# A change to a kernel

A Trainium2 kernel in raw Bass. Each change is traced through the code before it is run; then its result is given, and at the end why.

## The inputs

From the reference program:

~~~python
kernel_name = 'mk_adj_preln_d2_adj_256_a7e1ba'
~~~

The reference program's inputs, by name, type and shape:

~~~text
x: float32 [8, 2048, 256]
adj: int32 [2048, 2048]
L0_gnn_Wq: float32 [256, 256]
L0_gnn_bq: float32 [256]
L0_gnn_Wk: float32 [256, 256]
L0_gnn_bk: float32 [256]
L0_gnn_Wv: float32 [256, 256]
L0_gnn_bv: float32 [256]
L0_gnn_Wo: float32 [256, 256]
L0_gnn_bo: float32 [256]
L0_gnn_gamma: float32 [256]
L0_gnn_beta: float32 [256]
L1_gnn_W: float32 [256, 256]
L1_gnn_a: float32 [128]
~~~

## The kernel

This version passes the check below. Parts that the changes do not touch are left out, as marked.

~~~python
import math
import concourse.bass as bass
from concourse import mybir
from contextlib import ExitStack
ALU = mybir.AluOpType
ACT = mybir.ActivationFunctionType
AX_X = mybir.AxisListType.X
F32 = mybir.dt.float32
F16 = mybir.dt.float16
I32 = mybir.dt.int32
U8 = mybir.dt.uint8
RMAX = bass.bass_isa.ReduceOp.max
P = 128
IW = 512
CHUNK = 256
CLIP = 10.0
EPS = 1e-5
ALPHA = 0.2
LAG = 2
EBUF = 8
def spread(ap, n):
    p, m = ap.shape
    return ap.rearrange("p (a m) -> p a m", a=1).broadcast_to([p, n, m])
def layer0(nc, x, adjT, wqT, bq, wkT, bk, wvT, bv, bv_cols, woT, bo, gamma, beta, x1):
    B, N, F = x.shape
    NT = N // P
    KT = F // P
    D = F // 4
    PAIRS = F // (2 * D)
    IB = N // IW
    NCH = N // CHUNK
    JC = CHUNK // P
    assert PAIRS == KT == 2 and 2 * D == P and JC == 2 and NT % EBUF == 0
    LO, HI = math.exp(-CLIP), math.exp(CLIP)
    G_TR, G_V, G_QK, G_WO = KT * NT // 4, NT // 2, 2 * IB, NT // 2
    G_FIRST = G_TR + G_QK + G_V
    G_B = G_QK + G_TR + G_WO + G_QK + G_V
    T_IB, T_PR, T_B = NT, IB * NT, PAIRS * IB * NT
    C_IB, C_PR, C_B = NCH, IB * NCH, PAIRS * IB * NCH
    S_K, S_Q = 8 * 16, 4 * 16
    with ExitStack() as ctx_:
        def sb(name, shape, dt):
            return ctx_.enter_context(nc.sbuf_tensor(name, shape, dt))
        def sem(name):
            return ctx_.enter_context(nc.semaphore(name))
# ... lines 46 to 60 left out
        bq_c, bk_c = sb("a_bq", [P, PAIRS], F32), sb("a_bk", [P, PAIRS], F32)
        bv_r, bo_r = sb("a_bv", [P, F], F32), sb("a_bo", [P, F], F32)
        gamma_r, beta_r = sb("a_gamma", [P, F], F32), sb("a_beta", [P, F], F32)
        both = sb("a_both", [P, 2, IW], F32)
        h_sum = sb("a_h_sum", [P, KT, NCH], F32)
        v_sum = sb("a_v_sum", [P, PAIRS, NCH], F32)
        bv_c, bv_lo = sb("a_bv_c", [P, PAIRS], F32), sb("a_bv_lo", [P, PAIRS], F32)
        minus_lo = sb("a_minus_lo", [P, 1], F32)
        lo_sum = sb("a_lo_sum", [P, 1], F32)
        rz = sb("a_rz", [P, 2, IW], F32)
        ident = sb("a_ident", [P, P], F32)
        ones = sb("a_ones", [P, D], F32)
        half_neg = sb("a_half", [P, NT], F32)
        stats = sb("a_stats", [P, NT, 6], F32)
        var_eps = sb("a_var", [P, NT], F32)
        mv_x, mv_o = sb("a_mv_x", [P, NT, 2], F32), sb("a_mv_o", [P, NT, 2], F32)
        rstd_x, shift_x = sb("a_rstd_x", [P, NT], F32), sb("a_shift_x", [P, NT], F32)
        rstd_r, shift_r = sb("a_rstd_r", [P, NT], F32), sb("a_shift_r", [P, NT], F32)
        rstd_o = sb("a_rstd_o", [P, NT], F32)
        sc = ctx_.enter_context(nc.psum_tensor("a_sc", [P, 4, IW], F32))
        num = ctx_.enter_context(nc.psum_tensor("a_num", [P, 2, IW], F32))
        den = ctx_.enter_context(nc.psum_tensor("a_den", [P, 2, IW], F32))
# ... lines 83 to 85 left out
        const_ready = sem("a_const_ready")
# ... lines 87 to 92 left out
        pool_step = sem("a_pool_step")
        rstd_ready = sem("a_rstd_ready")
# ... lines 95 to 104 left out
        exp_ready = sem("a_exp_ready")
        cut = sem("a_cut")
        p_ready = sem("a_p_ready")
        both_ready = sem("a_both_ready")
        den_made = sem("a_den_made")
# ... lines 110 to 112 left out
        bv_scaled = sem("a_bv_scaled")
        p_used = sem("a_p_used")
        ln_ready = sem("a_ln_ready")
        rz_ready = sem("a_rz_ready")
        chunk_free = sem("a_chunk_free")
        ctx_added = sem("a_ctx_added")
        ctx_done = sem("a_ctx_done")
# ... lines 120 to 122 left out
        def stage(t):
            return e[:, 2 * (t % 2):2 * (t % 2) + 2, :, :].rearrange("p a b n -> p (a b n)").bitcast(I32)
        def rows_of(dram, b):
            return dram[bass.ds(b, 1), :, :].rearrange("a (t p) f -> p (a t) f", p=P)
        def g_qk1(b):
            return b * G_B + G_FIRST
        def g_tr_next(b):
            return b * G_B + G_FIRST + G_QK
        def g_wo(b, nxt):
            return b * G_B + G_FIRST + G_QK + (G_TR if nxt else 0)
        def g_qk_next(b):
            return b * G_B + G_FIRST + G_QK + G_TR + G_WO
        def g_v_next(b):
            return b * G_B + G_FIRST + G_QK + G_TR + G_WO + G_QK
        @block.sync
        def _(sp):
            sp.dma_start(h[:], rows_of(x, 0)).then_inc(x_in, 16)
            for w, src in ((wq, wqT), (wk, wkT), (wv, wvT), (wo, woT)):
                sp.dma_start(w[:], src.rearrange("(k p) n -> p k n", p=P)).then_inc(weights_in, 16)
            for c, src in ((bq_c, bq), (bk_c, bk), (bv_c, bv_cols)):
                sp.dma_start(c[:], src).then_inc(weights_in, 16)
            for r, src in ((bv_r, bv), (bo_r, bo), (gamma_r, gamma), (beta_r, beta)):
                sp.dma_start(r[:], src.rearrange("(a n) -> a n", a=1).broadcast_to([P, F])).then_inc(weights_in, 16)
            for t in range(NT):
                if t >= 2:
                    sp.wait_ge(mask_built, t - 1)
                sp.dma_start(stage(t), adjT[t * P:(t + 1) * P, :]).then_inc(adj_in[t % 2], 16)
            def stack(g):
                sp.wait_ge(group_free, g + 4 + IB)
                for hd in range(2):
                    mine = slice(hd * D, (hd + 1) * D)
                    for dst, src in ((kh_st, k_hi), (kl_st, k_lo)):
                        sp.dma_start(dst[0:D, hd, :], src[mine, :]).then_inc(k_stacked, 16)
                        sp.dma_start(dst[D:P, hd, :], src[mine, :]).then_inc(k_stacked, 16)
                sp.wait_ge(group_free, g + 4 + 2 * IB)
                for hd in range(2):
                    mine = slice(hd * D, (hd + 1) * D)
                    sp.dma_start(q_st[0:D, hd, :], q_hi[mine, :]).then_inc(q_stacked, 16)
                    sp.dma_start(q_st[D:P, hd, :], q_lo[mine, :]).then_inc(q_stacked, 16)
            def batch(b, nxt):
                sp.dma_start(xr[:], rows_of(x, b)).then_inc(xr_in, 16)
                if nxt:
                    sp.dma_start(h[:], rows_of(x, b + 1)).then_inc(x_in, 16)
                stack(g_qk1(b))
                if nxt:
                    stack(g_qk_next(b))
                sp.wait_ge(out_ready, b + 1)
                sp.dma_start(rows_of(x1, b), o[:]).then_inc(x1_stored, 16)
            sp.sem_inc(x1_stored, 16)
            stack(G_TR)
            with sp.Fori(0, B - 1) as b:
                batch(b, True)
            batch(B - 1, False)
            sp.wait_ge(x1_stored, 16 * (B + 1))
        @block.gpsimd
        def _(pool):
            pool.memset(ident[:], 0.0).then_inc(pool_step, 1)
            pool.memset(ones[:], 1.0).then_inc(const_ready, 1)
            pool.memset(minus_lo[:], -LO).then_inc(const_ready, 1)
            pool.memset(lo_sum[:], CHUNK * LO).then_inc(const_ready, 1)
            pool.memset(half_neg[:], -0.5).then_inc(pool_step, 1)
            pool.wait_ge(pool_step, 2)
            pool.affine_select(out=ident[:], in_=ident[:], compare_op=ALU.not_equal, fill=1.0, base=0,
                               pattern=[[-1, P]], channel_multiplier=1).then_inc(const_ready, 1)
            pool.wait_ge(weights_in, 176)
            def make_rstd(k, mv, rstd):
                pool.wait_ge(mv_ready, k + 1)
                pool.sem_inc(waited, 1)
                nc.gpsimd.tensor_scalar(var_eps[:], mv[:, :, 1], EPS, None, ALU.add).then_inc(pool_step, 1)
                pool.wait_ge(pool_step, k + 3)
                nc.gpsimd.tensor_tensor(rstd[:], var_eps[:], half_neg[:], ALU.pow).then_inc(rstd_ready, 1)
            def batch(b, nxt):
                if nxt:
                    make_rstd(2 * b + 1, mv_x, rstd_x)
                pool.wait_ge(o_ready, (b + 1) * NT)
                nc.gpsimd.tensor_tensor(o[:], o[:], spread(bo_r[:], NT), ALU.add).then_inc(bias_added, 1)
                nc.gpsimd.tensor_tensor(xr[:], xr[:], spread(beta_r[:], NT), ALU.add).then_inc(bias_added, 1)
                make_rstd(2 * b + (2 if nxt else 1), mv_o, rstd_o)
            make_rstd(0, mv_x, rstd_x)
            with pool.Fori(0, B - 1) as b:
                batch(b, True)
            batch(B - 1, False)
        @block.scalar
        def _(act):
            nc.scalar.preload_act_table_set("natural_log_exp_and_others")
            def make_h(t):
                nc.scalar.activation(h[:, t, :], h[:, t, :], ACT.Relu, bias=shift_x[:, t:t + 1],
                                     scale=rstd_x[:, t:t + 1]).then_inc(h_ready, 1)
            def make_o(t):
                nc.scalar.activation(o[:, t, :], xr[:, t, :], ACT.Relu, bias=shift_r[:, t:t + 1],
                                     scale=rstd_r[:, t:t + 1]).then_inc(o_ready, 1)
            def high_halves(first, pr):
                for g in range(G_QK):
                    to, bias = ((k_hi, bk_c), (q_hi, bq_c))[g // IB]
                    act.wait_ge(group_ready, first + g + 1)
                    nc.scalar.activation(to[:, (g % IB) * IW:(g % IB + 1) * IW], sc[:, g % 4, :], ACT.Identity,
                                         bias=bias[:, pr:pr + 1]).then_inc(hi_ready, 1)
            def invert(done, c):
                act.wait_ge(den_made, done + 2)
                act.wait_ge(ctx_added, done + 1)
                nc.scalar.activation(rz[:, c, :], den[:, c, :], ACT.Ln, bias=lo_sum[:]).then_inc(ln_ready, 1)
                act.wait_ge(ln_ready, done + 1)
                nc.scalar.activation(rz[:, c, :], rz[:, c, :], ACT.Exp, scale=-1.0).then_inc(rz_ready, 1)
            def cut_low(at, jt):
                slot = e[:, jt % EBUF, :, :]
                act.wait_ge(exp_ready, at + 1)
                nc.scalar.activation(slot, slot, ACT.Relu, bias=minus_lo[:]).then_inc(cut, 1)
            def scale_v_sums(b):
                act.wait_ge(v_sum_ready, b + 1)
                for pr in range(PAIRS):
                    last = nc.scalar.activation(v_sum[:, pr, :], den[:, 0, pr * NCH:(pr + 1) * NCH], ACT.Identity,
                                                bias=bv_lo[:, pr:pr + 1], scale=LO)
                last.then_inc(v_sum_made, 1)
            def attend(b, pr, nxt):
                t0, c0 = b * T_B + pr * T_PR, b * C_B + pr * C_PR
                def block_of(ib, first):
                    for jt in range(NT):
                        at = t0 + ib * T_IB + jt
                        act.wait_ge(scores_ready, at + 1)
                        act.wait_ge(p_used, at + 1)
                        if jt % JC == 0:
                            act.wait_ge(both_ready, c0 + ib * C_IB + jt // JC + 1)
                        nc.scalar.activation(e[:, jt % EBUF, :, :], sc[:, 2 * (jt % 2):2 * (jt % 2) + 2, :],
                                             ACT.Exp, scale=float(D) ** -0.5).then_inc(exp_ready, 1)
                        if not (first and jt == 0):
                            cut_low(at - 1, (jt - 1) % NT)
                        if first and pr == 1:
                            if nxt:
                                make_h(jt)
                            make_o(jt)
                        if jt % JC == 0 and not (first and jt < LAG * JC):
                            invert(c0 + ib * C_IB + jt // JC - LAG, (jt // JC) % 2)
                if pr == 1:
                    act.wait_ge(xr_in, 16 * b + 16)
                    act.wait_ge(kept, b + 1)
                    if nxt:
                        act.wait_ge(shift_ready, b + 2)
                block_of(0, True)
                with act.Fori(1, IB) as ib:
                    block_of(ib, False)
                cut_low(t0 + T_PR - 1, NT - 1)
                for c in range(LAG):
                    invert(c0 + C_PR - LAG + c, c % 2)
            def batch(b, nxt):
                attend(b, 0, nxt)
                high_halves(g_qk1(b), 1)
                act.wait_ge(x1_stored, 16 * b + 16)
                attend(b, 1, nxt)
                if nxt:
                    high_halves(g_qk_next(b), 0)
                    scale_v_sums(b + 1)
            act.wait_ge(shift_ready, 1)
            for t in range(NT):
                make_h(t)
            act.wait_ge(weights_in, 176)
            high_halves(G_TR, 0)
            act.wait_ge(const_ready, 4)
            act.wait_ge(bv_scaled, 1)
            scale_v_sums(0)
            act.wait_ge(mask_built, NT)
            with act.Fori(0, B - 1) as b:
                batch(b, True)
            batch(B - 1, False)
        @block.vector
        def _(dve):
            dve.sem_inc(group_free, 4)
            dve.sem_inc(chunk_free, 2)
            dve.sem_inc(ctx_added, 2)
            dve.sem_inc(both_ready, EBUF // JC)
            def stats_of(src, t):
                nc.vector.bn_stats(stats[:, t, :], src[:, t, :]).then_inc(stats_made, 1)
            def aggregate(k, mv):
                dve.wait_ge(stats_made, (k + 1) * NT)
                dve.sem_inc(waited, 1)
                for t in range(NT):
                    last = nc.vector.bn_aggr(mv[:, t, :], stats[:, t, :])
                last.then_inc(mv_ready, 1)
            def make_shift(k):
                dve.wait_ge(rstd_ready, k + 1)
                nc.vector.scalar_tensor_tensor(shift_x[:], mv_x[:, :, 0], -1.0, rstd_x[:], ALU.mult,
                                               ALU.mult).then_inc(shift_ready, 1)
            def keep():
                nc.vector.tensor_copy(rstd_r[:], rstd_x[:])
                nc.vector.tensor_copy(shift_r[:], shift_x[:]).then_inc(kept, 1)
            def move_hT(first):
                for g in range(G_TR):
# ... lines 309 to 311 left out
            def low_half(first, g, pr, halves):
# ... lines 313 to 315 left out
                nc.vector.scalar_tensor_tensor(lo[:, cols], sc[:, g % 4, :], bias[:, pr:pr + 1],
                                               hi[:, cols], ALU.add, ALU.subtract).then_inc(group_free, 1)
            def move_v(first, g):
                dve.wait_ge(group_ready, first + g + 1)
                nc.vector.tensor_tensor(v[:, 2 * g:2 * g + 2, :], sc[:, g % 4, :].rearrange("p (a f) -> p a f", a=2),
                                        spread(bv_r[:], 2), ALU.add).then_inc(group_free, 1)
            def sum_h(b, first):
                dve.wait_ge(group_free, first + G_TR + 4)
                nc.vector.reduce_sum(h_sum[:], hT[:].rearrange("p k (c n) -> p k c n", c=NCH),
                                     axis=AX_X).then_inc(h_summed, 1)
            def weigh(at, ib, jt):
                slot = e[:, jt % EBUF, :, :]
                dve.wait_ge(cut, at + 1)
                nc.vector.scalar_tensor_tensor(slot, slot, HI - LO, spread(mask[:, jt, bass.ds(ib * IW, IW)], 2),
                                               ALU.min, ALU.mult).then_inc(p_ready, 1)
            def add_tiles(at, done, jt):
                dve.wait_ge(p_ready, at + 1)
                dve.wait_ge(den_made, done + 1)
                nc.vector.tensor_tensor(both[:], e[:, (jt - 1) % EBUF, :, :], e[:, jt % EBUF, :, :],
                                        ALU.add).then_inc(both_ready, 1)
            def normalise(done, pr, c, cols, fresh):
                dve.wait_ge(rz_ready, done + 1)
                nc.vector.scalar_tensor_tensor(rz[:, c % 2, :], num[:, c % 2, :], v_sum[:, pr, c:c + 1],
                                               rz[:, c % 2, :], ALU.add, ALU.mult).then_inc(chunk_free, 1)
                dve.wait_ge(chunk_free, done + 3)
                if fresh:
                    nc.vector.tensor_copy(cols, rz[:, c % 2, :]).then_inc(ctx_added, 1)
                else:
                    nc.vector.tensor_tensor(cols, cols, rz[:, c % 2, :], ALU.add).then_inc(ctx_added, 1)
            def attend(b, pr, nxt):
                t0, c0 = b * T_B + pr * T_PR, b * C_B + pr * C_PR
                def block_of(ib, first):
                    for jt in range(NT):
                        if jt % JC == 0 and not (first and jt < LAG * JC):
                            c = jt // JC - LAG
                            cols = ctxT[:, pr, bass.ds((ib if c >= 0 else ib - 1) * IW, IW)]
                            normalise(c0 + ib * C_IB + c, pr, c % NCH, cols, c == 0)
                        weigh(t0 + ib * T_IB + jt, ib, jt)
                        if jt % JC == JC - 1:
                            add_tiles(t0 + ib * T_IB + jt, c0 + ib * C_IB + jt // JC, jt)
                        if first and pr == 0 and nxt:
                            if jt == 0:
                                dve.wait_ge(x_in, 16 * b + 32)
                            stats_of(h, jt)
                if pr == 0:
                    dve.wait_ge(v_sum_made, b + 1)
                block_of(0, True)
                if pr == 0 and nxt:
                    aggregate(2 * b + 1, mv_x)
                with dve.Fori(1, IB) as ib:
                    block_of(ib, False)
                for c in range(NCH - LAG, NCH):
                    normalise(c0 + C_PR - NCH + c, pr, c, ctxT[:, pr, N - IW:N], False)
                if pr == 0 and nxt:
                    make_shift(2 * b + 1)
            def centre(t):
                nc.vector.scalar_tensor_tensor(o[:, t, :], o[:, t, :], mv_o[:, t, 0:1], gamma_r[:], ALU.subtract,
                                               ALU.mult).then_inc(post_step, 1)
            def finish(t):
                return nc.vector.scalar_tensor_tensor(o[:, t, :], o[:, t, :], rstd_o[:, t:t + 1], xr[:, t, :],
                                                      ALU.mult, ALU.add)
            def batch(b, nxt):
                attend(b, 0, nxt)
                for g in range(G_QK):
                    low_half(g_qk1(b), g, 1, (2 * b + 1) * G_QK)
                attend(b, 1, nxt)
                nc.vector.drain().then_inc(ctx_done, 1)
                if nxt:
                    dve.wait_ge(h_ready, (b + 2) * NT)
                    move_hT(g_tr_next(b))
                dve.wait_ge(bias_added, 2 * b + 2)
                for g in range(G_WO):
                    dve.wait_ge(group_ready, g_wo(b, nxt) + g + 1)
                    rows = o[:, 2 * g:2 * g + 2, :]
                    nc.vector.tensor_tensor(rows, sc[:, g % 4, :].rearrange("p (a f) -> p a f", a=2), rows,
                                            ALU.add).then_inc(group_free, 1)
                    if g:
                        dve.wait_ge(group_free, g_wo(b, nxt) + g + 4)
                        stats_of(o, 2 * g - 2)
                        stats_of(o, 2 * g - 1)
                dve.wait_ge(group_free, g_wo(b, nxt) + G_WO + 4)
                stats_of(o, NT - 2)
                stats_of(o, NT - 1)
                k = 2 * b + (2 if nxt else 1)
                aggregate(k, mv_o)
                dve.wait_ge(mv_ready, k + 1)
                if nxt:
                    keep()
                    for g in range(G_QK):
                        low_half(g_qk_next(b), g, 0, (2 * b + 2) * G_QK)
                        centre(2 * g)
                        centre(2 * g + 1)
                    sum_h(b + 1, g_tr_next(b))
                    dve.wait_ge(rstd_ready, k + 1)
                    for g in range(G_V):
                        move_v(g_v_next(b), g)
                        dve.wait_ge(post_step, b * NT + 2 * g + 2)
                        finish(2 * g)
                        last = finish(2 * g + 1)
                else:
                    for t in range(NT):
                        centre(t)
                    dve.wait_ge(rstd_ready, k + 1)
                    for t in range(NT):
                        dve.wait_ge(post_step, b * NT + t + 1)
                        last = finish(t)
                last.then_inc(out_ready, 1)
            dve.wait_ge(x_in, 16)
            for t in range(NT):
                stats_of(h, t)
            aggregate(0, mv_x)
            make_shift(0)
            dve.wait_ge(shift_ready, 1)
            keep()
            for t in range(NT):
                dve.wait_ge(adj_in[t % 2], 16 * (t // 2 + 1))
                nc.vector.tensor_scalar(mask[:, t, :], stage(t), 0.0, None, ALU.not_equal).then_inc(mask_built, 1)
            dve.wait_ge(weights_in, 176)
            move_hT(0)
            for g in range(G_QK):
                low_half(G_TR, g, 0, 0)
            nc.vector.tensor_scalar(bv_lo[:], bv_c[:], CHUNK * LO, None, ALU.mult).then_inc(bv_scaled, 1)
            sum_h(0, 0)
            for g in range(G_V):
# ... lines 440 to 444 left out
        def _(pe):
            pe.wait_ge(const_ready, 4)
            pe.sem_inc(p_used, EBUF)
            pe.sem_inc(den_made, 1)
            def group(g):
                pe.wait_ge(group_free, g + 1)
            def transpose_h(first, tiles):
                for g in range(G_TR):
                    group(first + g)
                    pe.wait_ge(h_ready, tiles + 4 * (g // KT) + 4)
                    for k in range(4):
                        t = 4 * (g // KT) + k
                        last = nc.tensor.transpose(sc[:, g % 4, k * P:(k + 1) * P],
                                                   h[:, t, (g % KT) * P:(g % KT + 1) * P], ident[:])
                    last.then_inc(group_ready, 1)
# ... lines 460 to 486 left out
            def score(ib, jt):
                rows = slice(jt * P, (jt + 1) * P)
                for hd in range(2):
                    out = sc[:, 2 * (jt % 2) + hd, :]
                    q = q_st[:, hd, bass.ds(ib * IW, IW)]
                    nc.tensor.matmul(out, kh_st[:, hd, rows], q, start=True, stop=False)
                    last = nc.tensor.matmul(out, kl_st[:, hd, rows], q, start=False, stop=True)
                last.then_inc(scores_ready, 1)
            def sum_v(b):
# ... lines 496 to 500 left out
                last.then_inc(v_sum_ready, 1)
            def apply(at, done, jt, pr):
                c = (jt // JC) % 2
                if jt % JC == 0:
                    pe.wait_ge(chunk_free, done + 1)
                pe.wait_ge(p_ready, at + 1)
                for hd in range(2):
                    last = nc.tensor.matmul(num[hd * D:(hd + 1) * D, c, :],
                                            v[:, jt, pr * P + hd * D:pr * P + (hd + 1) * D],
                                            e[:, jt % EBUF, hd, :], start=(jt % JC == 0), stop=(jt % JC == JC - 1))
                last.then_inc(p_used, 1)
            def sum_weights(done, c):
                pe.wait_ge(both_ready, done + 1 + EBUF // JC)
                for hd in range(2):
                    last = nc.tensor.matmul(den[hd * D:(hd + 1) * D, c % 2, :], ones[:], both[:, hd, :],
                                            start=True, stop=True)
                last.then_inc(den_made, 1)
            def attend(b, pr):
                t0, c0 = b * T_B + pr * T_PR, b * C_B + pr * C_PR
                pe.wait_ge(k_stacked, (b * PAIRS + pr + 1) * S_K)
                pe.wait_ge(q_stacked, (b * PAIRS + pr + 1) * S_Q)
                score(0, 0)
                score(0, 1)
                if pr == 0:
                    pe.wait_ge(v_sum_made, b + 1)
                def block_of(ib, first, last):
                    for jt in range(NT):
                        at, chunk = t0 + ib * T_IB + jt, c0 + ib * C_IB + jt // JC
                        if jt + 2 < NT or not last:
                            pe.wait_ge(exp_ready, at + 1)
                            score(ib + (jt + 2) // NT, (jt + 2) % NT)
                        if jt % JC == 0 and not (first and jt == 0):
                            sum_weights(chunk - 1, (jt // JC - 1) % NCH)
                        apply(at, chunk, jt, pr)
                block_of(0, True, False)
                with pe.Fori(1, IB - 1) as ib:
                    block_of(ib, False, False)
                block_of(IB - 1, False, True)
                sum_weights(c0 + C_PR - 1, NCH - 1)
            def batch(b, nxt):
                pe.wait_ge(group_free, g_qk1(b) + 4)
                attend(b, 0)
                project_qk(g_qk1(b), 1)
                pe.wait_ge(group_free, g_qk1(b) + G_QK + 4)
                attend(b, 1)
                if nxt:
                    transpose_h(g_tr_next(b), (b + 1) * NT)
                pe.wait_ge(ctx_done, b + 1)
                project_context(g_wo(b, nxt))
                if nxt:
                    pe.wait_ge(group_free, g_tr_next(b) + G_TR + 4)
                    project_qk(g_qk_next(b), 0)
                    project_v(g_v_next(b))
                    sum_v(b + 1)
# ... lines 555 to 563 left out
def layer1(nc, x1, adjT, w, a, s_dram, out):
    B, N, F = x1.shape
    NT, KT, D = N // P, F // P, F // 4
    HEADS = F // D
    HW = 2 * IW
    FX = F + 2 * HEADS
    NH = KT * N // HW
    TB = NH * NT
    PB = 4
    TK = IW // P
    G_TR, G_PJ = KT * NT // 4, NT
    G_PREP = G_TR + G_PJ + 2
    G_END = 3
    ROWS, MEAN = G_PREP - 2, G_PREP - 1
# ... lines 578 to 589 left out
    with ExitStack() as ctx_:
        def sb(name, shape, dt):
            return ctx_.enter_context(nc.sbuf_tensor(name, shape, dt))
        def sem(name):
            return ctx_.enter_context(nc.semaphore(name))
# ... lines 595 to 611 left out
        ones = sb("b_ones", [P, 32], F32)
# ... lines 613 to 622 left out
        rz = sb("b_rz", [P, TK, 2, 2], F32)
        stats = sb("b_stats", [P, NT, 6], F32)
        mv = sb("b_mv", [P, NT, 2], F32)
        var_eps, half_neg = sb("b_var", [P, NT], F32), sb("b_half", [P, NT], F32)
        rstd, shift = sb("b_rstd", [P, NT], F32), sb("b_shift", [P, NT], F32)
        num = ctx_.enter_context(nc.psum_tensor("b_num", [P, 2, 2, IW], F32))
        den = ctx_.enter_context(nc.psum_tensor("b_den", [P, 2, IW], F32))
        pj = ctx_.enter_context(nc.psum_tensor("b_pj", [P, 2, IW], F32))
# ... lines 631 to 635 left out
        const_ready = sem("b_const_ready")
        pool_step = sem("b_pool_step")
# ... lines 638 to 645 left out
        rstd_ready = sem("b_rstd_ready")
# ... lines 647 to 671 left out
        def groups_of(first, nxt):
            return [g for g in order if (nxt or g[0] == "end") and not (first and g[:2] == ("end", -1))]
# ... lines 674 to 677 left out
        def last_banks():
            used = G_PREP + len(groups_of(True, True)) + len(groups_of(False, False))
            return [(used + k) % 2 for k in range(G_END)]
# ... lines 681 to 685 left out
        def stage(t):
            return p[:, t % 2, :, :].rearrange("p a n -> p (a n)").bitcast(I32)
        def stage_h(t):
            return p[:, 2 + t % 2, 0, :].bitcast(F16)
        def rows_of(dram, b):
            return dram[bass.ds(b, 1), :, :].rearrange("a (t p) f -> p (a t) f", p=P)
# ... lines 692 to 695 left out
        def _(sp):
            sp.dma_start(hv[:], rows_of(x1, 0)).then_inc(x_in, 16)
            sp.dma_start(wx[:, :, 0:F], w.rearrange("(k p) n -> p k n", p=P)).then_inc(weights_in, 16)
            sp.dma_start(a_r[:], a.rearrange("(a n) -> a n", a=1).broadcast_to([P, 2 * D])).then_inc(weights_in, 16)
            for t in range(NT):
                if t >= 2:
                    sp.wait_ge(mask_built, 2 * (t - 1))
                sp.dma_start(stage(t), adjT[t * P:(t + 1) * P, :]).then_inc(adj_in[t % 2], 16)
            def rows_out(b):
                sp.wait_ge(prep_free, b * G_PREP + ROWS + 1)
                sp.sem_inc(waited, 1)
                sp.dma_start(s_dram, s_rows[:]).then_inc(s_out, 16)
                sp.wait_ge(s_out, 16 * b + 16)
                sp.sem_inc(waited, 1)
            def spread_s(b, heads):
                for hd in heads:
                    row = s_dram[hd * NT:(hd + 1) * NT, :].rearrange("(a t) p -> a (t p)", a=1)
                    sp.dma_start(r[:, hd, :], row.broadcast_to([P, N])).then_inc(s_in[hd], 16)
            def load_part(b, n, first):
                if not (first and n < 2):
                    sp.wait_ge(out_stored[n % 2], 16 * (2 * b + n // 2))
                    sp.sem_inc(waited, 1)
                sp.dma_start(xr[:, n % 2, :, :], part_of(x1, b, n)).then_inc(xr_in[n % 2], 16)
            def store_part(b, n):
                sp.wait_ge(out_ready, b * NH + n + 1)
                sp.sem_inc(waited, 1)
                sp.dma_start(part_of(out, b, n), xr[:, n % 2, :, :]).then_inc(out_stored[n % 2], 16)
            def batch(b, first, nxt):
                load_part(b, 0, first)
                if not first:
                    sp.wait_ge(p_ready, b * TB)
                    sp.sem_inc(waited, 1)
                spread_s(b, (2, 3))
                if nxt:
                    sp.wait_ge(u_ready[1], b + 1)
                    sp.sem_inc(waited, 1)
                    sp.dma_start(hv[:], rows_of(x1, b + 1)).then_inc(x_in, 16)
                if not first:
                    store_part(b - 1, 3)
                load_part(b, 1, first)
                store_part(b, 0)
                load_part(b, 2, first)
                store_part(b, 1)
                load_part(b, 3, first)
                if nxt:
                    for hd in (2, 3):
                        sp.wait_ge(s_in[hd], 16 * b + 16)
                        sp.sem_inc(waited, 1)
                    rows_out(b + 1)
                    sp.wait_ge(p_ready, b * TB + TB // 2)
                    sp.sem_inc(waited, 1)
                    spread_s(b + 1, (0, 1))
                store_part(b, 2)
            rows_out(0)
            spread_s(0, (0, 1))
            batches(sp, batch)
            store_part(B - 1, 3)
            for k in range(2):
                sp.wait_ge(out_stored[k], 16 * B * NH // 2)
        @block.gpsimd
        def _(pool):
            pool.memset(ident[:], 0.0).then_inc(pool_step, 1)
            pool.memset(half_neg[:], -0.5).then_inc(pool_step, 1)
            pool.memset(ones[:], 1.0).then_inc(const_ready, 1)
            pool.memset(ones_h[:], 1.0).then_inc(const_ready, 1)
            pool.wait_ge(pool_step, 2)
            pool.affine_select(out=ident[:], in_=ident[:], compare_op=ALU.not_equal, fill=1.0, base=0,
                               pattern=[[-1, P]], channel_multiplier=1).then_inc(const_ready, 1)
            with pool.Fori(0, B) as b:
                pool.wait_ge(mv_ready, b + 1)
                pool.sem_inc(waited, 1)
                nc.gpsimd.tensor_scalar(var_eps[:], mv[:, :, 1], EPS, None, ALU.add).then_inc(pool_step, 1)
                pool.wait_ge(pool_step, b + 3)
                nc.gpsimd.tensor_tensor(rstd[:], var_eps[:], half_neg[:], ALU.pow).then_inc(rstd_ready, 1)
                pool.wait_ge(dmax_ready, b + 1)
                pool.sem_inc(waited, 1)
                nc.gpsimd.partition_all_reduce(top[:], dmax[:], P, RMAX).then_inc(top_ready, 1)
# ... lines 773 to 775 left out
            def make_h(b):
                act.wait_ge(shift_ready, b + 1)
                for t in range(NT):
                    nc.scalar.activation(hv[:, t, :], hv[:, t, :], ACT.Relu, bias=shift[:, t:t + 1],
                                         scale=rstd[:, t:t + 1]).then_inc(h_ready, 1)
# ... lines 781 to 810 left out
            def exp_neg(b, n):
                act.wait_ge(neg_ready, b * NH + n + 1)
                nc.scalar.activation(neg[:], neg[:], ACT.Exp).then_inc(neg_exp, 1)
            def batch(b, first, nxt):
                at = bank_of(first, nxt)
                def move(k0, k1):
                    if nxt:
                        for k in range(k0, k1):
                            move_group(b + 1, k, at[("prep", k)])
                if not first:
                    copy_sums(b - 1, 3)
                make_r(b, (2, 3))
                if not first:
                    exp_neg(b - 1, 3)
                copy_sums(b, 0)
                exp_neg(b, 0)
                if nxt:
                    make_h(b + 1)
                copy_sums(b, 1)
                move(0, 6)
                exp_neg(b, 1)
                move(6, G_TR + G_PJ)
                copy_sums(b, 2)
                move(ROWS, ROWS + 1)
                if nxt:
                    make_gq(b + 1)
                    move(MEAN, MEAN + 1)
                exp_neg(b, 2)
                if nxt:
                    make_r(b + 1, (0, 1))
# ... lines 841 to 850 left out
            def stats_of(t):
                nc.vector.bn_stats(stats[:, t, :], hv[:, t, :]).then_inc(stats_made, 1)
            def aggregate(b):
                dve.wait_ge(stats_made, (b + 1) * NT)
                dve.sem_inc(waited, 1)
                for t in range(NT):
                    last = nc.vector.bn_aggr(mv[:, t, :], stats[:, t, :])
                last.then_inc(mv_ready, 1)
            def make_shift(b):
                dve.wait_ge(rstd_ready, b + 1)
                nc.vector.scalar_tensor_tensor(shift[:], mv[:, :, 0], -1.0, rstd[:], ALU.mult,
                                               ALU.mult).then_inc(shift_ready, 1)
# ... lines 863 to 909 left out
            def batch(b, first, nxt):
                at = bank_of(first, nxt)
                if not first:
                    dve.wait_ge(p_ready, b * TB)
                nc.vector.tensor_copy(q[:], q_next[:]).then_inc(q_taken, 1)
                dve.wait_ge(q_taken, b + 1)
                for n in range(NH):
                    if n % 2 == 0:
                        dve.wait_ge(r_ready, b * HEADS + n + 2)
                    for jt in range(NT):
                        weigh(b, n, jt)
                        i = n * NT + jt
                        if i in (4, 5):
                            make_u(b, i - 2)
                        if jt == 6 and not (first and n == 0):
                            bb, nn = (b, n - 1) if n else (b - 1, 3)
                            finish_sums(bb, nn, [at[("end", n - 1, k)] for k in range(G_END)])
                        if jt == 9 and not (first and n == 0):
                            finish_elu(*((b, n - 1) if n else (b - 1, 3)))
                        if nxt:
                            if 10 <= i < 10 + NT:
                                if i == 10:
                                    dve.wait_ge(x_in, 16 * b + 32)
                                stats_of(i - 10)
                            if i == 26:
                                aggregate(b + 1)
                            if i == 28:
                                make_shift(b + 1)
                            if i == 49:
                                take_s(b + 1)
                            if i == 50:
                                scale_top(b + 1)
                            if i in (52, 53):
                                make_u(b + 1, i - 52)
# ... lines 944 to 1005 left out
            def finish(b, n, k, bank):
                pe.wait_ge(sums_copied, 2 * (b * NH + n) + min(k, 1) + 1)
                src = den_s[:, n % 2, :] if k == 0 else num_s[:, n % 2, k - 1, :]
                for i in range(TK):
                    last = nc.tensor.transpose(pj[:, bank, i * P:(i + 1) * P], src[:, i * P:(i + 1) * P], ident[:])
                last.then_inc(end_ready, 1)
# ... lines 1012 to 1015 left out
            def batch(b, first, nxt):
                groups, at = groups_of(first, nxt), bank_of(first, nxt)
                if first:
                    before = [(prep_free, ROWS + 1), (prep_free, MEAN + 1)]
                else:
                    before = [released(b - 1, g_) for g_ in order[-2:]]
                frees = before + [released(b, g_) for g_ in groups]
                done = 0
                for n in range(NH):
                    s, pr = n % 2, n // 2
                    m = b * NH + n
                    rows = (n % 2) * HW
                    if not (first and n < 2):
                        pe.wait_ge(sums_copied, 2 * (m - 1))
                    if n % 2 == 0:
                        if n == 0:
                            pe.wait_ge(prep_free, (b + 1) * G_PREP)
                        pe.wait_ge(u_ready[pr], b + 1)
                    for ib in range(2):
                        alone = lone[0:1, rows + ib * IW:rows + (ib + 1) * IW]
                        for k in range(2):
                            nc.tensor.matmul(num[k * D:(k + 1) * D, s, ib, :],
                                             mean_v[0:1, pr * P + k * D:pr * P + (k + 1) * D], alone,
                                             start=True, stop=False)
                    for ib in range(2):
                        alone = lone[0:1, rows + ib * IW:rows + (ib + 1) * IW]
                        for k in range(2):
                            c = 2 * k + ib
                            nc.tensor.matmul(den[c * 32:(c + 1) * 32, s, :], ones[0:1, :], alone,
                                             start=True, stop=False)
                    for jt in range(NT):
                        end = jt == NT - 1
                        pe.wait_ge(p_ready, b * TB + n * NT + jt + 1)
                        for ib in range(2):
                            for k in range(2):
                                nc.tensor.matmul(num[k * D:(k + 1) * D, s, ib, :],
                                                 u[:, jt, pr * P + k * D:pr * P + (k + 1) * D],
                                                 p[:, jt % PB, k, ib * IW:(ib + 1) * IW], start=False, stop=end)
                        for ib in range(2):
                            for k in range(2):
                                c = 2 * k + ib
                                last = nc.tensor.matmul(den[c * 32:(c + 1) * 32, s, :], g32[:, jt, 2 * pr + k, :],
                                                        p[:, jt % PB, k, ib * IW:(ib + 1) * IW],
                                                        start=False, stop=end)
                        last.then_inc(p_used, 1)
                        for g_ in behind[n * NT + jt]:
                            if g_ not in at:
                                continue
                            pe.wait_ge(*frees[done])
                            done += 1
                            if g_[0] == "prep":
                                prepare(b + 1, g_[1], at[g_])
                            else:
                                bb, nn = (b, g_[1]) if g_[1] >= 0 else (b - 1, 3)
                                finish(bb, nn, g_[2], at[g_])
# ... lines 1071 to 1097 left out
def kernel(**inputs):
# ... lines 1099 to 1104 left out
    def put(name, a):
        a = _np.ascontiguousarray(a)
        arrays[name] = a
        return nc.dram_tensor(name, a.shape, _mybir.dt.from_np(a.dtype), kind="ExternalInput").ap()
    x = _np.asarray(inputs["x"])
    B, N, F = x.shape
# ... lines 1111 to 1118 left out
    x1 = nc.dram_tensor("x1", (B, N, F), f32, kind="Internal").ap()
    s_rows = nc.dram_tensor("s_rows", (4 * N // P, P), f32, kind="Internal").ap()
    out = nc.dram_tensor("out", (B, N, F), f32, kind="ExternalOutput").ap()
# ... lines 1122 to 1126 left out
~~~

## The check

Each version is built for the chip and then run in the instruction-level simulator with its race detector on. The run must end, and the outputs must be finite and agree with the reference within bounds. A version can fail by a data race, a semaphore race, a deadlock, NaN or inf, wrong values, a read of memory that it has not written, or a refusal by the build. The simulator fills memory that was never written with NaN and refuses most reads of bytes that still belong to an earlier tile. The race detector takes semaphore waits and drains, with what follows from them, as order. Queue order serves between TensorE's matmuls and transposes, except in the row-tile case below; on another engine it does not order a compute instruction's write after an earlier compute instruction's read, whatever the distance. It also counts as data races, when nothing orders them, two engines on one PSUM bank and 32-partition quadrant, reads included; two matmuls from different row tiles of one tiling mode into one bank and quadrant; and two Pool instructions in which different Q7 cores both read or both write the same 16 partitions, the cores being counted from each operand's start partition. A wait on an engine's compute instruction covers its earlier compute instructions. Most reads of SBUF or PSUM bytes last written under another tensor's name are refused, padding included.

## Change 1, to the kernel above

~~~diff
--- before.py
+++ after.py
@@ -16,7 +16,8 @@
 CLIP = 10.0
 EPS = 1e-5
 ALPHA = 0.2
-LAG = 2
+BEHIND = 2
+LAG = 3
 EBUF = 8
 def spread(ap, n):
     p, m = ap.shape
@@ -61,19 +62,17 @@
         bq_c, bk_c = sb("a_bq", [P, PAIRS], F32), sb("a_bk", [P, PAIRS], F32)
         bv_r, bo_r = sb("a_bv", [P, F], F32), sb("a_bo", [P, F], F32)
         gamma_r, beta_r = sb("a_gamma", [P, F], F32), sb("a_beta", [P, F], F32)
-        both = sb("a_both", [P, 2, IW], F32)
+        both = sb("a_both", [P, 2, 2, IW], F32)
         h_sum = sb("a_h_sum", [P, KT, NCH], F32)
         v_sum = sb("a_v_sum", [P, PAIRS, NCH], F32)
         bv_c, bv_lo = sb("a_bv_c", [P, PAIRS], F32), sb("a_bv_lo", [P, PAIRS], F32)
-        minus_lo = sb("a_minus_lo", [P, 1], F32)
-        lo_sum = sb("a_lo_sum", [P, 1], F32)
-        rz = sb("a_rz", [P, 2, IW], F32)
+        consts = sb("a_consts", [P, 3], F32)
+        minus_lo, lo_sum, half_neg = (consts[:, i:i + 1] for i in range(3))
+        part = sb("a_part", [P, IW], F32)
         ident = sb("a_ident", [P, P], F32)
         ones = sb("a_ones", [P, D], F32)
-        half_neg = sb("a_half", [P, NT], F32)
         stats = sb("a_stats", [P, NT, 6], F32)
-        var_eps = sb("a_var", [P, NT], F32)
-        mv_x, mv_o = sb("a_mv_x", [P, NT, 2], F32), sb("a_mv_o", [P, NT, 2], F32)
+        mv = sb("a_mv", [P, NT, 2], F32)
         rstd_x, shift_x = sb("a_rstd_x", [P, NT], F32), sb("a_shift_x", [P, NT], F32)
         rstd_r, shift_r = sb("a_rstd_r", [P, NT], F32), sb("a_shift_r", [P, NT], F32)
         rstd_o = sb("a_rstd_o", [P, NT], F32)
@@ -113,7 +112,7 @@
         bv_scaled = sem("a_bv_scaled")
         p_used = sem("a_p_used")
         ln_ready = sem("a_ln_ready")
-        rz_ready = sem("a_rz_ready")
+        inverse_ready = sem("a_inverse_ready")
         chunk_free = sem("a_chunk_free")
         ctx_added = sem("a_ctx_added")
         ctx_done = sem("a_ctx_done")
@@ -178,27 +177,27 @@
         def _(pool):
             pool.memset(ident[:], 0.0).then_inc(pool_step, 1)
             pool.memset(ones[:], 1.0).then_inc(const_ready, 1)
-            pool.memset(minus_lo[:], -LO).then_inc(const_ready, 1)
-            pool.memset(lo_sum[:], CHUNK * LO).then_inc(const_ready, 1)
-            pool.memset(half_neg[:], -0.5).then_inc(pool_step, 1)
+            pool.memset(minus_lo, -LO).then_inc(const_ready, 1)
+            pool.memset(lo_sum, CHUNK * LO).then_inc(const_ready, 1)
+            pool.memset(half_neg, -0.5).then_inc(pool_step, 1)
             pool.wait_ge(pool_step, 2)
             pool.affine_select(out=ident[:], in_=ident[:], compare_op=ALU.not_equal, fill=1.0, base=0,
                                pattern=[[-1, P]], channel_multiplier=1).then_inc(const_ready, 1)
             pool.wait_ge(weights_in, 176)
-            def make_rstd(k, mv, rstd):
+            def make_rstd(k, rstd):
                 pool.wait_ge(mv_ready, k + 1)
                 pool.sem_inc(waited, 1)
-                nc.gpsimd.tensor_scalar(var_eps[:], mv[:, :, 1], EPS, None, ALU.add).then_inc(pool_step, 1)
+                nc.gpsimd.tensor_scalar(rstd[:], mv[:, :, 1], EPS, None, ALU.add).then_inc(pool_step, 1)
                 pool.wait_ge(pool_step, k + 3)
-                nc.gpsimd.tensor_tensor(rstd[:], var_eps[:], half_neg[:], ALU.pow).then_inc(rstd_ready, 1)
+                nc.gpsimd.tensor_tensor(rstd[:], rstd[:], half_neg.broadcast_to([P, NT]), ALU.pow).then_inc(rstd_ready, 1)
             def batch(b, nxt):
                 if nxt:
-                    make_rstd(2 * b + 1, mv_x, rstd_x)
+                    make_rstd(2 * b + 1, rstd_x)
                 pool.wait_ge(o_ready, (b + 1) * NT)
                 nc.gpsimd.tensor_tensor(o[:], o[:], spread(bo_r[:], NT), ALU.add).then_inc(bias_added, 1)
                 nc.gpsimd.tensor_tensor(xr[:], xr[:], spread(beta_r[:], NT), ALU.add).then_inc(bias_added, 1)
-                make_rstd(2 * b + (2 if nxt else 1), mv_o, rstd_o)
-            make_rstd(0, mv_x, rstd_x)
+                make_rstd(2 * b + (2 if nxt else 1), rstd_o)
+            make_rstd(0, rstd_x)
             with pool.Fori(0, B - 1) as b:
                 batch(b, True)
             batch(B - 1, False)
@@ -218,15 +217,14 @@
                     nc.scalar.activation(to[:, (g % IB) * IW:(g % IB + 1) * IW], sc[:, g % 4, :], ACT.Identity,
                                          bias=bias[:, pr:pr + 1]).then_inc(hi_ready, 1)
             def invert(done, c):
-                act.wait_ge(den_made, done + 2)
-                act.wait_ge(ctx_added, done + 1)
-                nc.scalar.activation(rz[:, c, :], den[:, c, :], ACT.Ln, bias=lo_sum[:]).then_inc(ln_ready, 1)
+                act.wait_ge(den_made, done + 3)
+                nc.scalar.activation(den[:, c, :], den[:, c, :], ACT.Ln, bias=lo_sum).then_inc(ln_ready, 1)
                 act.wait_ge(ln_ready, done + 1)
-                nc.scalar.activation(rz[:, c, :], rz[:, c, :], ACT.Exp, scale=-1.0).then_inc(rz_ready, 1)
+                nc.scalar.activation(den[:, c, :], den[:, c, :], ACT.Exp, scale=-1.0).then_inc(inverse_ready, 1)
             def cut_low(at, jt):
                 slot = e[:, jt % EBUF, :, :]
                 act.wait_ge(exp_ready, at + 1)
-                nc.scalar.activation(slot, slot, ACT.Relu, bias=minus_lo[:]).then_inc(cut, 1)
+                nc.scalar.activation(slot, slot, ACT.Relu, bias=minus_lo).then_inc(cut, 1)
             def scale_v_sums(b):
                 act.wait_ge(v_sum_ready, b + 1)
                 for pr in range(PAIRS):
@@ -287,11 +285,11 @@
         def _(dve):
             dve.sem_inc(group_free, 4)
             dve.sem_inc(chunk_free, 2)
-            dve.sem_inc(ctx_added, 2)
+            dve.sem_inc(ctx_added, 1)
             dve.sem_inc(both_ready, EBUF // JC)
             def stats_of(src, t):
                 nc.vector.bn_stats(stats[:, t, :], src[:, t, :]).then_inc(stats_made, 1)
-            def aggregate(k, mv):
+            def aggregate(k):
                 dve.wait_ge(stats_made, (k + 1) * NT)
                 dve.sem_inc(waited, 1)
                 for t in range(NT):
@@ -299,7 +297,7 @@
                 last.then_inc(mv_ready, 1)
             def make_shift(k):
                 dve.wait_ge(rstd_ready, k + 1)
-                nc.vector.scalar_tensor_tensor(shift_x[:], mv_x[:, :, 0], -1.0, rstd_x[:], ALU.mult,
+                nc.vector.scalar_tensor_tensor(shift_x[:], mv[:, :, 0], -1.0, rstd_x[:], ALU.mult,
                                                ALU.mult).then_inc(shift_ready, 1)
             def keep():
                 nc.vector.tensor_copy(rstd_r[:], rstd_x[:])
@@ -331,17 +329,18 @@
             def add_tiles(at, done, jt):
                 dve.wait_ge(p_ready, at + 1)
                 dve.wait_ge(den_made, done + 1)
-                nc.vector.tensor_tensor(both[:], e[:, (jt - 1) % EBUF, :, :], e[:, jt % EBUF, :, :],
+                nc.vector.tensor_tensor(both[:, (jt // JC) % 2, :, :], e[:, (jt - 1) % EBUF, :, :], e[:, jt % EBUF, :, :],
                                         ALU.add).then_inc(both_ready, 1)
             def normalise(done, pr, c, cols, fresh):
-                dve.wait_ge(rz_ready, done + 1)
-                nc.vector.scalar_tensor_tensor(rz[:, c % 2, :], num[:, c % 2, :], v_sum[:, pr, c:c + 1],
-                                               rz[:, c % 2, :], ALU.add, ALU.mult).then_inc(chunk_free, 1)
+                dve.wait_ge(inverse_ready, done + 1)
+                dve.wait_ge(ctx_added, done + 1)
+                nc.vector.scalar_tensor_tensor(part[:], num[:, c % 2, :], v_sum[:, pr, c:c + 1],
+                                               den[:, c % 2, :], ALU.add, ALU.mult).then_inc(chunk_free, 1)
                 dve.wait_ge(chunk_free, done + 3)
                 if fresh:
-                    nc.vector.tensor_copy(cols, rz[:, c % 2, :]).then_inc(ctx_added, 1)
+                    nc.vector.tensor_copy(cols, part[:]).then_inc(ctx_added, 1)
                 else:
-                    nc.vector.tensor_tensor(cols, cols, rz[:, c % 2, :], ALU.add).then_inc(ctx_added, 1)
+                    nc.vector.tensor_tensor(cols, cols, part[:], ALU.add).then_inc(ctx_added, 1)
             def attend(b, pr, nxt):
                 t0, c0 = b * T_B + pr * T_PR, b * C_B + pr * C_PR
                 def block_of(ib, first):
@@ -361,7 +360,7 @@
                     dve.wait_ge(v_sum_made, b + 1)
                 block_of(0, True)
                 if pr == 0 and nxt:
-                    aggregate(2 * b + 1, mv_x)
+                    aggregate(2 * b + 1)
                 with dve.Fori(1, IB) as ib:
                     block_of(ib, False)
                 for c in range(NCH - LAG, NCH):
@@ -369,7 +368,7 @@
                 if pr == 0 and nxt:
                     make_shift(2 * b + 1)
             def centre(t):
-                nc.vector.scalar_tensor_tensor(o[:, t, :], o[:, t, :], mv_o[:, t, 0:1], gamma_r[:], ALU.subtract,
+                nc.vector.scalar_tensor_tensor(o[:, t, :], o[:, t, :], mv[:, t, 0:1], gamma_r[:], ALU.subtract,
                                                ALU.mult).then_inc(post_step, 1)
             def finish(t):
                 return nc.vector.scalar_tensor_tensor(o[:, t, :], o[:, t, :], rstd_o[:, t:t + 1], xr[:, t, :],
@@ -397,7 +396,7 @@
                 stats_of(o, NT - 2)
                 stats_of(o, NT - 1)
                 k = 2 * b + (2 if nxt else 1)
-                aggregate(k, mv_o)
+                aggregate(k)
                 dve.wait_ge(mv_ready, k + 1)
                 if nxt:
                     keep()
@@ -423,7 +422,7 @@
             dve.wait_ge(x_in, 16)
             for t in range(NT):
                 stats_of(h, t)
-            aggregate(0, mv_x)
+            aggregate(0)
             make_shift(0)
             dve.wait_ge(shift_ready, 1)
             keep()
@@ -445,7 +444,7 @@
         def _(pe):
             pe.wait_ge(const_ready, 4)
             pe.sem_inc(p_used, EBUF)
-            pe.sem_inc(den_made, 1)
+            pe.sem_inc(den_made, 2)
             def group(g):
                 pe.wait_ge(group_free, g + 1)
             def transpose_h(first, tiles):
@@ -512,7 +511,7 @@
             def sum_weights(done, c):
                 pe.wait_ge(both_ready, done + 1 + EBUF // JC)
                 for hd in range(2):
-                    last = nc.tensor.matmul(den[hd * D:(hd + 1) * D, c % 2, :], ones[:], both[:, hd, :],
+                    last = nc.tensor.matmul(den[hd * D:(hd + 1) * D, c % 2, :], ones[:], both[:, c % 2, hd, :],
                                             start=True, stop=True)
                 last.then_inc(den_made, 1)
             def attend(b, pr):
@@ -523,19 +522,24 @@
                 score(0, 1)
                 if pr == 0:
                     pe.wait_ge(v_sum_made, b + 1)
+                def follow(ib, jt, first):
+                    chunk = c0 + ib * C_IB + jt // JC
+                    if jt % JC == 0 and not first:
+                        sum_weights(chunk - 1, (jt // JC - 1) % NCH)
+                    apply(t0 + ib * T_IB + jt, chunk, jt % NT, pr)
                 def block_of(ib, first, last):
                     for jt in range(NT):
-                        at, chunk = t0 + ib * T_IB + jt, c0 + ib * C_IB + jt // JC
                         if jt + 2 < NT or not last:
-                            pe.wait_ge(exp_ready, at + 1)
+                            pe.wait_ge(exp_ready, t0 + ib * T_IB + jt + 1)
                             score(ib + (jt + 2) // NT, (jt + 2) % NT)
-                        if jt % JC == 0 and not (first and jt == 0):
-                            sum_weights(chunk - 1, (jt // JC - 1) % NCH)
-                        apply(at, chunk, jt, pr)
+                        if not (first and jt < BEHIND):
+                            follow(ib, jt - BEHIND, first and jt == BEHIND)
                 block_of(0, True, False)
                 with pe.Fori(1, IB - 1) as ib:
                     block_of(ib, False, False)
                 block_of(IB - 1, False, True)
+                for k in range(BEHIND):
+                    follow(IB, k - BEHIND, False)
                 sum_weights(c0 + C_PR - 1, NCH - 1)
             def batch(b, nxt):
                 pe.wait_ge(group_free, g_qk1(b) + 4)
~~~

### Trace

1. The diff in order.
   - Constants: `BEHIND = 2` is new and `LAG` goes from 2 to 3.
   - SBUF: `both` gains a two-slot axis. `consts` holds `minus_lo`, `lo_sum` and `half_neg`. `part` replaces `rz`. `mv` replaces `mv_x`/`mv_o`, and `var_eps` goes.
   - Semaphore `rz_ready` becomes `inverse_ready`.
   - Pool: memsets into columns of `consts`; `make_rstd` works in place in `rstd`.
   - Scalar: `invert` works in place in PSUM `den[:, c, :]` and waits `den_made >= done + 3`; its `ctx_added` wait goes.
   - Vector: `ctx_added` starts at 1. `aggregate`, `make_shift` and `centre` use `mv`. `add_tiles` writes a slot of `both`. `normalise` reads `num` and `den`, writes `part`, and waits `ctx_added`.

2. Sizes. The staging of int32 rows, and `i == 26` straight after `10 + NT` in layer 1, fit N = 2048. So NT = 16, IB = 4, NCH = 8, JC = 2, C_PR = 32. SBUF growth is 4096 bytes for `both` less 2048 for `rz` to `part`, less a few hundred for the small tensors. That is under 2 KiB, and the total cannot be formed from the printed lines.

3. `consts`. Each column is memset by Pool. `act.wait_ge(const_ready, 4)` covers `minus_lo` and `lo_sum`; `pool.wait_ge(pool_step, 2)` covers `half_neg` before the power op. The column broadcast over NT has step 0 and dim 0 intact. Closed.

4. Shared `mv`. Could `aggregate(2b+2)` overwrite means that `make_shift(2b+1)` still reads? Between them Vector waits `h_ready >= (b+2)*NT`, which Scalar produces only after `shift_ready`. At start, `dve.wait_ge(shift_ready, 1)` follows `make_shift(0)`. Pool's read ends before `rstd_ready`, on which Vector waits. `centre` reads are covered by the `post_step` waits before the next batch's `aggregate`. Closed.

5. In-place `rstd`. The first write now falls before the power op, but after `mv_ready`. For `rstd_x`, `keep()` precedes the next `aggregate`, whose `stats_made` wait covers it, and the `make_h` reads are covered by the `h_ready` wait. For `rstd_o`, Pool waits `o_ready`, which follows `x1_stored` and so `out_ready`. No fault there.

6. `both` slots. `add_tiles` for chunk q waits `den_made >= q+1`. With 2 given at start, that means q-1 completions, so `sum_weights(q-2)` is done, the last reader of slot q%2. `sum_weights(q)` waits `both_ready >= q+5`, which with 4 given is add q. The counts agree.

7. `follow`. At step jt = 2q the tensor queue scores tile 2q+2, then runs `sum_weights(q-2)` and `apply` of tile 2q-2, whose chunk is q-1. The first trip, jt = 2, is `follow(0, 0, True)` with no sum. In a later block jt = 0 gives jt-2 = -2, so -2//2 = -1 and tile -2 % 16 = 14: correct. The tail `follow(IB, -2)` and `follow(IB, -1)` apply tiles 14 and 15, with `sum_weights` of chunk 30, then chunk 31 at the end. A deadlock check: `exp` of tile t needs `apply` t-8, while the tensor queue has applied through t-3. No cycle appears.

8. `part` and `ctx_added`. `normalise(done)` waits `ctx_added >= done+1`; with 1 given, chunk done-1 has been added. This closes the write after read on `part` and the read after write on `cols`.

9. Overwrite of `den` by `sum_weights(q)`. It sits behind `apply` of chunk q, which waited `chunk_free >= q+1`. With 2 given, `normalise(q-2)` is finished and its read of that slot is over. That is sound provided `invert` and `normalise` of a chunk use the chunk's own slot.

10. Does `invert` use that slot? The two calls are unchanged: `invert(c0 + ib * C_IB + jt // JC - LAG, (jt // JC) % 2)` and, at the end, `invert(c0 + C_PR - LAG + c, c % 2)`. With LAG = 2 the parity of the chunk and of the second argument agreed. With LAG = 3:
    - jt = 6: chunk 0, second argument 3 % 2 = 1. Chunk 0's sum is in `den[:, 0]`.
    - jt = 8: chunk 1, argument 0.
    - second block, jt = 0: chunk 5, argument 0; 5 is odd.
    - tail: chunks 29, 30, 31 with arguments 0, 1, 0.
    
    Every call names the other bank. c0 is a multiple of 32, so it cannot repair the parity.

11. What touches bank 1 when `invert(0, 1)` runs? It waits `den_made >= 3`, which is 2 + 1, so only `sum_weights(0)` is known done. `sum_weights(1)` writes `den[:, 1, :]` at tensor step jt = 6, after `exp_ready >= 7`, `score(8)` and `both_ready >= 6`. Scalar issues this Ln after `exp` of tile 6 and `cut_low` of tile 5. So both sides follow `exp` of tile 6. Could a later wait order them? `sum_weights(1)` waits on nothing from the Ln, and the Ln waits on no increment from `sum_weights(1)`. The `chunk_free` wait of `apply` of chunk 1 is met by the initial 2. The two accesses are unordered: Ln reads and writes the bank that two matmuls write.

12. The Trainium skill's PSUM page says that two engines on one bank and quadrant at once collide, with no arbitration. Here even the bytes are the same. In general `invert(q-3)` touches the slot of chunk q-2, whose sum is made at tensor step 2q, so the conflict recurs. `normalise(0)` also multiplies by an uninverted `den[:, 0]`, giving wrong values, and bank 1 may be read before its first sum.

13. `normalise` takes `num` as first tensor and `den` as second, both in PSUM. The PSUM page allows a VectorE instruction one PSUM tensor input; a second is read as zeros with no error. That is a second fault. Whether the builder refuses it is not shown; on the page's words it gives wrong values rather than a refusal.

14. Weighing. The slot mismatch is certain on every run, and the unordered pair on `den[:, 1]` comes at the first `invert`, before any output is compared. A build refusal over two PSUM inputs is possible but unsupported. Wrong values lie behind the race. The forecast is a data race on the `den` bank between the Ln of `invert` and the matmuls of `sum_weights`.

Verdict before the run: it fails with a data race (chance of passing: 3 in 100).

### Result

The version was refused by the build.

~~~text
AssertionError: scalar_tensor_tensor: in0 and in1 cannot both be in PSUM; an instruction reads at most one non-scalar input from PSUM (copy one to SBUF first)
  line 377, in batch: attend(b, 0, nxt)
  line 361, in attend: block_of(0, True)
  line 351, in block_of: normalise(c0 + ib * C_IB + c, pr, c % NCH, cols, c == 0)
  line 337, in normalise: nc.vector.scalar_tensor_tensor(part[:], num[:, c % 2, :], v_sum[:, pr, c:c + 1],
~~~

## Trying a fix

Step 13 found it: `normalise` at line 337 gives `num` as in0 and `den` as in1. A copy of `den` into `part`, with a wait, keeps the in-place inversion. Step 10's slot fault remains; both `invert` calls must take the chunk's own parity.

~~~diff
--- before.py
+++ after.py
@@ -115,4 +115,5 @@
         inverse_ready = sem("a_inverse_ready")
         chunk_free = sem("a_chunk_free")
+        part_ready = sem("a_part_ready")
         ctx_added = sem("a_ctx_added")
         ctx_done = sem("a_ctx_done")
@@ -250,5 +251,5 @@
                             make_o(jt)
                         if jt % JC == 0 and not (first and jt < LAG * JC):
-                            invert(c0 + ib * C_IB + jt // JC - LAG, (jt // JC) % 2)
+                            invert(c0 + ib * C_IB + jt // JC - LAG, (jt // JC - LAG) % 2)
                 if pr == 1:
                     act.wait_ge(xr_in, 16 * b + 16)
@@ -261,5 +262,5 @@
                 cut_low(t0 + T_PR - 1, NT - 1)
                 for c in range(LAG):
-                    invert(c0 + C_PR - LAG + c, c % 2)
+                    invert(c0 + C_PR - LAG + c, (C_PR - LAG + c) % 2)
             def batch(b, nxt):
                 attend(b, 0, nxt)
@@ -335,6 +336,8 @@
                 dve.wait_ge(inverse_ready, done + 1)
                 dve.wait_ge(ctx_added, done + 1)
+                nc.vector.tensor_copy(part[:], den[:, c % 2, :]).then_inc(part_ready, 1)
+                dve.wait_ge(part_ready, done + 1)
                 nc.vector.scalar_tensor_tensor(part[:], num[:, c % 2, :], v_sum[:, pr, c:c + 1],
-                                               den[:, c % 2, :], ALU.add, ALU.mult).then_inc(chunk_free, 1)
+                                               part[:], ALU.add, ALU.mult).then_inc(chunk_free, 1)
                 dve.wait_ge(chunk_free, done + 3)
                 if fresh:
~~~

The multiply now has one PSUM input, and `part_ready` orders it after the copy. `ctx_added` still guards `part`, and `chunk_free` follows both PSUM reads. With its own parity, `invert(q)` follows `sum_weights(q)`, while `sum_weights(q + 2)` follows `normalise(q)`. One semaphore is added and no SBUF. The remaining risk is a fault in the tensor queue, which the refusal kept from being built, or in a left-out line; a pass is likely. Chance of passing: 84 in 100.

The patched version passed the check.

The run confirms that the patched version builds and passes the check; it was not run on a chip. The patch cures the fault for the check. It keeps the in-place inversion in `den` and adds one Vector copy and one wait per chunk. Copying `num` into `part` instead would also leave one PSUM input. No run tested the two parity edits or `part_ready` alone.

## Why change 1 failed

The deciding rule is the builder's, and the PSUM page of the Trainium skill states the same limit: a VectorE instruction takes at most one tensor input from PSUM. Before the change, the reciprocal lay in `rz`, allocated with `sb`, so only `num` came from PSUM.

The slot mismatch of step 10 is a separate fault by the code's arithmetic, which the refused build never ran. Its rule is that an odd `LAG` flips the parity between a tile's chunk and the chunk that is inverted beside it, so the slot has to be taken from the inverted chunk.

On a chip. The build refuses this version, so no program exists and nothing reaches a chip.

The trace in hindsight. Step 13 found the deciding operands and cited the limit, then set it aside: "on the page's words it gives wrong values rather than a refusal". It took a description of the silicon's behaviour as if it told what the build permits. The check lists a refusal by the build among the ways to fail, and the build comes before any run.

Step 14 repeats the error with "A build refusal over two PSUM inputs is possible but unsupported", so the race was ranked first. Both tensors' `psum_tensor` declarations are printed or stand in the code before the change, so the breach could be seen without a run.

Steps 10 and 11 named a real second fault by the code's arithmetic. The race that they predict was never run, and neither were step 12's "recurs" and "before its first sum". Step 12's "multiplies by an uninverted `den[:, 0]`" is too flat: nothing makes `invert(1, 0)`, which inverts that bank, wait for `normalise(0)`, so the bank could already be inverted when it is read. The patched version mends the parity in both calls, but no run shows what the mismatch alone would have done.

To carry over. When a change moves an intermediate from SBUF into PSUM, list the memory of every tensor input of each VectorE instruction that reads it. Two non-scalar inputs from PSUM to one `scalar_tensor_tensor` are refused by this build, ahead of any race or wrong value.
